# A change to a kernel

A Trainium2 kernel in Tile for eight cores. Each change is traced through the code before it is run; then its result is given, and at the end why.

## The inputs

From the reference program:

~~~python
kernel_name = 'mk_xattn_seq_d1_seqx_r2_6139e0'
~~~

The reference program's inputs, by name, type and shape, before any split over the cores:

~~~text
x: bfloat16 [4, 1024, 512]
ctx_1024: bfloat16 [4, 1024, 512]
L0_xattn_qkv_w: bfloat16 [1536, 512]
L0_xattn_sa_out_w: bfloat16 [512, 512]
L0_xattn_sa_out_b: bfloat16 [512]
L0_xattn_r_w1: bfloat16 [128, 512]
L0_xattn_r_b1: bfloat16 [128]
L0_xattn_r_w2: bfloat16 [1, 128]
L0_xattn_r_b2: bfloat16 [1]
L0_xattn_ca_in_w: bfloat16 [1536, 512]
L0_xattn_ca_in_b: bfloat16 [1536]
L0_xattn_ca_out_w: bfloat16 [512, 512]
L0_xattn_ca_out_b: bfloat16 [512]
L0_xattn_ff_w1: bfloat16 [2048, 512]
L0_xattn_ff_b1: bfloat16 [2048]
L0_xattn_ff_w2: bfloat16 [512, 2048]
L0_xattn_ff_b2: bfloat16 [512]
L0_xattn_n1_g: bfloat16 [512]
L0_xattn_n1_b: bfloat16 [512]
L0_xattn_n2_g: bfloat16 [512]
L0_xattn_n2_b: bfloat16 [512]
L0_xattn_n3_g: bfloat16 [512]
L0_xattn_n3_b: bfloat16 [512]
~~~

## The kernel

This version passes the check below. Lines that stand in the diff are not repeated here, as marked.

~~~python
from contextlib import ExitStack
import concourse.bass as bass
import concourse.tile as tile
from concourse import mybir
from concourse.kernels.custom_comms.mesh import tile_mesh_allgather_device
F32 = mybir.dt.float32
BF = mybir.dt.bfloat16
ACTF = mybir.ActivationFunctionType
ALU = mybir.AluOpType
ENG = mybir.EngineType
EPS = 1e-5
P = "L0_xattn_"
def input_shard_spec():
    return {"ctx_1024": (("core_a", "core_b"), None, None)}
class Fillers:
    def __init__(self):
        self.gens = []
        self.tick = 0
    def add(self, gen, front=False):
        ent = [gen, 0]
        if front:
            ent.append(True)
            n = sum(1 for e in self.gens if len(e) > 2)
            self.gens.insert(n, ent)
        else:
            self.gens.append(ent)
        return ent
    def _step(self, ent):
        try:
            d = next(ent[0])
            ent[1] = self.tick + (d or 0)
            return True
        except StopIteration:
            self.gens.remove(ent)
            return False
    def pull(self, n=1):
        for _ in range(n):
            self.tick += 1
            for ent in list(self.gens):
                if ent[1] >= self.tick:
                    continue
                if self._step(ent):
                    break
    def ensure(self, ent):
        while ent in self.gens:
            self.tick += 1
            self._step(ent)
def kernel(tc, ins, outs):
    nc = tc.nc
    out = outs[0]
    x = ins["x"]
    ctx = ins["ctx_1024"]
    W = {k[len(P):]: v for k, v in ins.items() if k.startswith(P)}
    pid = nc.partition_id()
    bidx = pid // 2
    h = pid % 2
    with ExitStack() as es:
        cp = es.enter_context(tc.tile_pool(name="cp", bufs=1))
        wk = es.enter_context(tc.tile_pool(name="wk", bufs=3))
        scp = es.enter_context(tc.tile_pool(name="scp", bufs=3, space=bass.MemoryType.PSUM))
        mmp = es.enter_context(tc.tile_pool(name="mmp", bufs=2, space=bass.MemoryType.PSUM))
        def sc_tile(dt=F32):
# ... lines 63 to 69 stand in the diff
            for j, hh in ((0, h), (1, 1 - h)):
                nc.sync.dma_start(out=xall[:, s0:s1, j, :],
                                  in_=xv[bass.ds(bidx, 1), bass.ds(hh, 1)][0, 0][:, s0:s1, :])
        def wT(name, rows, r0=0, tname=None):
            src = W[name]
# ... lines 75 to 134 stand in the diff
            mv = wk.tile([128, n, 2], F32, name="mv" + name, tag="mv%d" % n)
            for i, s in enumerate(srcs):
                nc.vector.bn_stats(out=st[:, i, :], in_=s)
            for i in range(n):
                nc.vector.bn_aggr(out=mv[:, i, :], in_=st[:, i, :])
            ve = wk.tile([128, n], F32, name="ve" + name, tag="ve%d" % n)
            nc.vector.tensor_scalar(out=ve[:], in0=mv[:, :, 1], scalar1=EPS, scalar2=None, op0=ALU.add)
            rs = wk.tile([128, n], F32, name="rs" + name, tag="rs%d" % n)
            nc.gpsimd.tensor_tensor(out=rs[:], in0=ve[:], in1=mhalf[:, 0:n], op=ALU.pow)
            return mv, rs
        def normalize(dst, src, mv, rs, i):
            nc.vector.tensor_scalar(out=dst, in0=src, scalar1=mv[:, i, 0:1], scalar2=rs[:, i:i + 1],
                                    op0=ALU.subtract, op1=ALU.mult)
        KT = cp.tile([128, 4, 8, 128], BF, name="KT")
        QT = cp.tile([128, 4, 4, 128], BF, name="QT")
        Va = cp.tile([128, 8, 16, 33], BF, name="Va")
        VM = cp.tile([128, 8, 528], BF, name="VM")
        KcT = cp.tile([128, 4, 1024], BF, name="KcT")
        QcT = cp.tile([128, 4, 4, 128], BF, name="QcT")
# ... lines 154 to 177 stand in the diff
                for j in range(2):
                    nc.tensor.transpose(pt[:, (dc * 2 + j) * 128:(dc * 2 + j + 1) * 128],
# ... lines 180 to 186 stand in the diff
                    nc.vector.tensor_scalar(out=xT[:, dc], in0=src, scalar1=g1[:, dc:dc + 1],
                                            scalar2=b1n[:, dc:dc + 1], op0=ALU.mult, op1=ALU.add)
            yield 1
            for op in range(2):
                ps = ps_of()
                for o2 in range(2):
                    oc = 2 * op + o2
                    for dc in range(4):
                        nc.tensor.matmul(ps[:, o2 * 256:o2 * 256 + 256], lhsT=wkT[:, dc, oc * 128:(oc + 1) * 128],
# ... lines 196 to 205 stand in the diff
                for dc in range(4):
                    nc.tensor.matmul(ps[:, oc * 128:oc * 128 + 128], lhsT=wqT[:, dc, oc * 128:(oc + 1) * 128],
                                     rhs=xT[:, dc, 0, :], start=dc == 0, stop=dc == 3)
            nc.vector.tensor_copy(out=QT[:, :, s, :], in_=ps[:, 0:512].rearrange("p (a b) -> p a b", a=4))
            yield 0
            for j in range(2):
                pos = 2 * s + j
                ps = ps_of()
# ... lines 214 to 223 stand in the diff
        usc = cp.tile([128, 4], F32, name="usc")
        def hilo(src, n, name):
            t = cp.tile([128, n, 2, 16], BF, name="hl" + name)
            l = cp.tile([128, n, 16], F32, name="hll" + name)
            nc.vector.tensor_copy(out=t[:, :, 0, :], in_=src)
            nc.vector.tensor_tensor(out=l[:], in0=src, in1=t[:, :, 0, :], op=ALU.subtract)
# ... lines 230 to 236 stand in the diff
                                           op0=ALU.mult, op1=ALU.mult)
            wts = cp.tile([128, 2, 8, 4], BF, name="wts")
            nc.vector.memset(wts[:], 0.0)
            hi = cp.tile([128, 2, 8], BF, name="hi")
            lo = cp.tile([128, 2, 8], F32, name="lo")
            nc.vector.tensor_copy(out=hi[:], in_=rw[:])
            nc.vector.tensor_tensor(out=lo[:], in0=rw[:], in1=hi[:], op=ALU.subtract)
            for b in range(2):
                pr = slice(64 * b, 64 * b + 64)
                nc.vector.tensor_copy(out=wts[pr, :, :, b], in_=hi[pr])
                nc.vector.tensor_copy(out=wts[pr, :, :, 2 + b], in_=lo[pr])
            ps = mm_tile()
            v = ps[:, 0:128].rearrange("p (c t k) -> p c t k", c=4, t=8)
            first = True
            for dc in range(4):
                for t in range(8):
# ... lines 253 to 259 stand in the diff
            nc.vector.tensor_copy(out=xb[:].rearrange("p a b c -> p (a b c)"), in_=ps[:, 0:128])
# ... lines 261 to 268 stand in the diff
            for oc in range(4):
                for dc in range(4):
                    nc.tensor.matmul(ps[:, oc * 32:oc * 32 + 32], lhsT=wkT[:, dc, oc * 128:(oc + 1) * 128],
                                     rhs=xbh[:, dc, :, :], start=dc == 0, stop=dc == 3)
            brs = cp.tile([128, 4, 2, 16], F32, name="brs")
            nc.vector.tensor_copy(out=brs[:].rearrange("p a b c -> p (a b c)"), in_=ps[:, 0:128])
            br = cp.tile([128, 4, 16], F32, name="br")
            nc.vector.tensor_tensor(out=br[:], in0=brs[:, :, 0, :], in1=brs[:, :, 1, :], op=ALU.add)
            brh = hilo(br[:], 4, "b")
            yield 1
            ps = mm_tile()
            for oc in range(4):
                nc.tensor.matmul(ps[:, 0:32], lhsT=rw1T[:, oc, :], rhs=brh[:, oc, :, :], start=oc == 0, stop=oc == 3)
            hds = cp.tile([128, 32], F32, name="hds")
# ... lines 283 to 294 stand in the diff
            nc.vector.scalar_tensor_tensor(out=rr[:], in0=rsb[:, 0:16], scalar=rb2[:], in1=rsb[:, 16:32],
                                           op0=ALU.add, op1=ALU.add)
            nc.vector.tensor_scalar(out=rr[:], in0=rr[:], scalar1=0.0, scalar2=None, op0=ALU.is_gt)
            kt = cp.tile([128, 4, 2], F32, name="kt")
            for b in range(2):
                pr = slice(64 * b, 64 * b + 64)
                nc.vector.tensor_copy(out=kt[pr].rearrange("p a b -> p (a b)"),
                                      in_=rr[pr, :].rearrange("p (t b) -> p t b", b=2)[:, :, b])
            kd = cp.tile([128, 4], F32, name="kd")
            nc.vector.tensor_tensor(out=kd[:], in0=kt[:, :, 1], in1=kt[:, :, 0], op=ALU.subtract)
            nc.vector.tensor_scalar(out=kd[:], in0=kd[:], scalar1=hcol[:], scalar2=None, op0=ALU.mult)
            nc.vector.tensor_tensor(out=kpos[:, :, 0], in0=kt[:, :, 0], in1=kd[:], op=ALU.add)
            nc.vector.tensor_tensor(out=kpos[:, :, 1], in0=kt[:, :, 1], in1=kd[:], op=ALU.subtract)
            nc.vector.tensor_scalar(out=nkeep[:], in0=kpos[:, :, 0], scalar1=-1.0, scalar2=1.0, op0=ALU.mult, op1=ALU.add)
# ... lines 309 to 319 stand in the diff
                    nc.gpsimd.tensor_tensor(out=VS[:, s], in0=VS[:, s], in1=VS[:, s - 1], op=ALU.add)
        def g_U(s):
# ... lines 322 to 328 stand in the diff
            nc.vector.tensor_scalar(out=U[:], in0=ps[:], scalar1=usc[:, s:s + 1], scalar2=None, op0=ALU.mult)
            yield 0
        def g_crossK(oc):
            for half in range(2):
                ps = mm_tile()
# ... lines 334 to 351 stand in the diff
                for i in range(4):
                    pr = slice(32 * i, 32 * i + 32)
                    lhsT = KT[pr, t, pos, :] if phase == 0 else KcT[pr, t, pos * 128:(pos + 1) * 128]
                    q = (QT if phase == 0 else QcT)[pr, t, s, :]
                    o = (i % 2) * 512 + jj * 128
                    nc.tensor.matmul(tiles[i // 2][:, o:o + 128], lhsT=lhsT, rhs=q, start=True, stop=True,
                                     tile_position=(32 * i, 0), skip_group_check=True)
            sc = 512.0 ** -0.5 if phase == 0 else 32.0 ** -0.5
# ... lines 360 to 373 stand in the diff
        U_t = {}
        def pv(phase, s, t, batches):
            accT = mm_tile()
            acc = accT[:, 0:132].rearrange("p (b c) -> p b c", b=4)
            first = True
            n = sum(len(b[0]) for b in batches)
            for i in range(4):
                k = 0
# ... lines 382 to 388 stand in the diff
                        first = False
            if (phase, s) not in attn_t:
                attn_t[phase, s] = wk.tile([128, 512], BF, name="attn", tag="a1", bufs=5)
            attn = attn_t[phase, s]
            den = denall[:, phase, s, 4 * t:4 * t + 4]
            rec = wk.tile([128, 4], F32, name="rec", tag="rec")
            av = attn[:, 128 * t:128 * t + 128].rearrange("p (a b) -> p a b", a=4)
            rb = rec[:].unsqueeze(2).to_broadcast([128, 4, 32])
            if phase == 0:
                nc.vector.tensor_scalar(out=den, in0=acc[:, :, 32], scalar1=nkeep[:, s:s + 1], scalar2=None, op0=ALU.add)
                nc.vector.reciprocal(out=rec[:], in_=den)
                nc.vector.tensor_scalar(out=rec[:], in0=rec[:], scalar1=kpos[:, s, 0:1], scalar2=None, op0=ALU.mult)
                tmp = wk.tile([128, 4, 32], F32, name="tmpa", tag="tmpa")
                nc.vector.tensor_tensor(out=tmp[:], in0=acc[:, :, 0:32], in1=rb, op=ALU.mult)
                nc.gpsimd.tensor_tensor(out=av, in0=tmp[:],
                                        in1=U_t[s][:, 128 * t:128 * t + 128].rearrange("p (a b) -> p a b", a=4), op=ALU.add)
            else:
                nc.vector.tensor_copy(out=den, in_=acc[:, :, 32])
                nc.vector.reciprocal(out=rec[:], in_=den)
                nc.vector.tensor_tensor(out=av, in0=acc[:, :, 0:32], in1=rb, op=ALU.mult)
        def transp4(src, g=None, b=None):
# ... lines 410 to 416 stand in the diff
                for dc in range(4):
                    nc.vector.tensor_scalar(out=o[:, dc, :], in0=pt[:, dc * 128:dc * 128 + 128],
                                            scalar1=g[:, dc:dc + 1], scalar2=b[:, dc:dc + 1], op0=ALU.mult, op1=ALU.add)
            return o
        def proj_res(phase, s, aT, w):
            ps = mm_tile()
# ... lines 423 to 440 stand in the diff
            for oc in range(4):
                for dc in range(4):
                    nc.tensor.matmul(ps[:, oc * 128:oc * 128 + 128], lhsT=cqT[:, dc, oc * 128:(oc + 1) * 128],
                                     rhs=yT[:, dc, :], start=dc == 0, stop=dc == 3)
            nc.vector.tensor_tensor(out=QcT[:, :, s, :], in0=ps[:].rearrange("p (a b) -> p a b", a=4),
                                    in1=cibf[:, 0:4].unsqueeze(2).to_broadcast([128, 4, 128]), op=ALU.add)
            yield 0
        ov = out.rearrange("b (s j p) d -> b s p j d", j=2, p=128)
        def g_chain1(s, last):
# ... lines 450 to 460 stand in the diff
                    fc = 4 * fq + f
                    for dc in range(4):
                        nc.tensor.matmul(ps[:, f * 128:f * 128 + 128], lhsT=f1T[:, dc, fc * 128:(fc + 1) * 128],
                                         rhs=yT[:, dc, :], start=dc == 0, stop=dc == 3)
                for f in range(4):
                    fc = 4 * fq + f
                    if last and f % 2:
                        nc.scalar.activation(out=hT[:, fc, :], in_=ps[:, f * 128:f * 128 + 128], func=ACTF.Relu,
                                             bias=fb1[:, fc:fc + 1])
                    else:
                        nc.vector.tensor_scalar(out=hT[:, fc, :], in0=ps[:, f * 128:f * 128 + 128],
                                                scalar1=fb1[:, fc:fc + 1], scalar2=0.0, op0=ALU.add, op1=ALU.max)
                yield 0
            for lo, hi in ((0, 8), (8, 16)) if not last else ((0, 16),):
                ps = mm_tile()
                for fc in range(lo, hi):
                    nc.tensor.matmul(ps[:], lhsT=hT[:, fc, :], rhs=f2T[:, fc, :], start=fc == lo, stop=fc == hi - 1)
                if hi < 16:
                    nc.vector.tensor_tensor(out=res[:, s, :], in0=ps[:], in1=res[:, s, :], op=ALU.add)
                    yield 0
            ofin = wk.tile([128, 512], BF, name="ofin", tag="a1", bufs=5)
            nc.vector.tensor_tensor(out=ofin[:], in0=ps[:], in1=res[:, s, :], op=ALU.add)
            every = wk.tile([128, 8, 512], BF, name="every", tag="big8", bufs=2)
            tile_mesh_allgather_device(tc, every[:], ofin[:], "R p f -> S p R f", replica_groups=[list(range(8))])
            for b in range(4):
# ... lines 486 to 508 stand in the diff
        chains0 = {}
        def flush_pv():
            phase, s, t, bs = pend.pop(0)
            if phase == 0 and t == 0:
# ... lines 513 to 521 stand in the diff
            if t == 3:
                if phase == 0:
                    chains0[s] = F.add(g_chain0(s), front=True)
                else:
                    F.add(g_chain1(s, s == 3), front=True)
        for gi, (phase, s, t) in enumerate(groups):
            if phase == 0 and t == 0 and s:
                F.ensure(projs[s])
            if phase == 1:
                if t == 0:
                    while any(p[0] == 0 and p[1] <= s for p in pend):
                        flush_pv()
                    F.ensure(chains0[s])
                if s == 0:
                    F.ensure(crossK[t])
            if gi == 4:
                crossV = F.add(g_crossV())
                crossK = [F.add(g_crossK(oc)) for oc in range(4)]
            if phase == 1 and s == 0 and t == 0:
                F.ensure(crossV)
            poss = list(range(2 * s + 2)) if phase == 0 else list(range(8))
            chunks = [poss[i:i + 4] for i in range(0, len(poss), 4)]
            bs = []
            for ci, ch in enumerate(chunks):
                bs.append(batch(phase, s, t, ch))
                if ci == 0:
                    lag = 3 if gi < 4 else 1
                    k = 0
                    while len(pend) >= lag and k < 2:
                        flush_pv()
                        k += 1
                F.pull(1)
            if phase == 1 or s < 2:
                F.pull(1)
            pend.append((phase, s, t, bs))
        while pend:
            flush_pv()
        while F.gens:
            F.pull(1)
~~~

## The check

Each version is built for the chip and then run in the instruction-level simulator with its race detector on. The run must end, and the outputs must be finite and agree with the reference within bounds. A version can fail by a data race, a semaphore race, a deadlock, NaN or inf, wrong values, a read of memory that it has not written, or a refusal by the build. The simulator fills memory that was never written with NaN and refuses most reads of bytes that still belong to an earlier tile. Tile gives a tile its slot at its first write; tiles of one tag take their slots in the order in which the code first writes them, while other ready work may be reordered; a deadlock over slots is found when the kernel is built.

## Change 1, to the kernel above

~~~diff
--- before.py
+++ after.py
@@ -63,7 +63,7 @@
             return scp.tile([128, 1024 if dt == F32 else 2048], dt, tag="sc", name="sc")
         def mm_tile(dt=F32):
             return mmp.tile([128, 512 if dt == F32 else 1024], dt, tag="mm", name="mm")
-        es.enter_context(tc.manual_schedule(engines={ENG.PE, ENG.Activation, ENG.SP}))
+        es.enter_context(tc.manual_schedule(engines={ENG.PE, ENG.Activation, ENG.SP, ENG.DVE, ENG.Pool}))
         xall = wk.tile([128, 4, 2, 512], BF, name="xall", tag="big8", bufs=2)
         xv = x.rearrange("b (s j p) d -> b j p s d", j=2, p=128)
         def load_x(s0, s1):
@@ -75,60 +75,80 @@
             t = cp.tile([128, src.shape[1] // 128, rows], BF, name=tname or name)
             nc.sync.dma_start_transpose(out=t[:], in_=src[r0:r0 + rows, :])
             return t
+        prow = cp.tile([64, 128], BF, name="prow")
+        ROWS = [("n1_g", 4), ("n1_b", 4), ("r_b1", 1), ("r_w2", 1), ("n2_g", 4), ("n2_b", 4), ("n3_g", 4),
+                ("n3_b", 4), ("ca_in_b", 12), ("ff_b1", 16)]
+        col = {}
+        o = 0
+        for name, n in ROWS:
+            src = W[name] if name != "r_w2" else W[name][0]
+            nc.scalar.dma_start(out=prow[o:o + n, :], in_=src.rearrange("(c p) -> c p", p=128))
+            col[name] = (o, n)
+            o += n
+        NP = o
+        rb2b = cp.tile([128, 1], BF, name="rb2b")
+        nc.scalar.dma_start(out=rb2b[:], in_=W["r_b2"][0:1].partition_broadcast(128))
+        def brow(name, lo, n):
+            t = cp.tile([128, n], BF, name=name + "_b%d" % lo)
+            nc.sync.dma_start(out=t[:], in_=W[name][lo:lo + n].partition_broadcast(128))
+            return t
         load_x(0, 1)
         wkT = wT("qkv_w", 512, 512, "wkT")
         wqT = wT("qkv_w", 512, 0, "wqT")
+        wvT = wT("qkv_w", 512, 1024, "wvT")
+        load_x(1, 2)
         x0 = wk.tile([128, 8, 512], BF, name="x0", tag="big8", bufs=2)
-        nc.sync.dma_start(out=x0[:], in_=x[0].rearrange("(t p) d -> p t d", p=128))
-        load_x(1, 4)
-        wvT = wT("qkv_w", 512, 1024, "wvT")
+        x0v = x[0].rearrange("(t p) d -> p t d", p=128)
+        for q in range(2):
+            nc.sync.dma_start(out=x0[:, 4 * q:4 * q + 4, :], in_=x0v[:, 4 * q:4 * q + 4, :])
+        load_x(2, 4)
         rw1T = wT("r_w1", 128)
         ctxT = cp.tile([128, 4, 1024], BF, name="ctxT")
         nc.sync.dma_start_transpose(out=ctxT[:], in_=ctx[0])
         cvT = wT("ca_in_w", 512, 1024, "cvT")
+        sob = brow("sa_out_b", 0, 512)
         soT = wT("sa_out_w", 512)
         ckT = wT("ca_in_w", 512, 512, "ckT")
+        cob = brow("ca_out_b", 0, 512)
         cqT = wT("ca_in_w", 512, 0, "cqT")
         coT = wT("ca_out_w", 512)
+        fb2 = brow("ff_b2", 0, 512)
         f1T = wT("ff_w1", 2048)
         f2T = wT("ff_w2", 512)
-        def colb(eng, name, n):
-            tb = cp.tile([128, n], BF, name=name + "_cb")
-            eng.dma_start(out=tb[:], in_=W[name].rearrange("(c p) -> p c", p=128))
-            return tb
-        def cast(tb, n, name):
-            t = cp.tile([128, n], F32, name=name)
-            nc.vector.tensor_copy(out=t[:], in_=tb[:])
-            return t
-        g1b, b1b = colb(nc.scalar, "n1_g", 4), colb(nc.scalar, "n1_b", 4)
-        rb1b = colb(nc.scalar, "r_b1", 1)
-        rw2b = cp.tile([128, 1], BF, name="rw2b")
-        nc.scalar.dma_start(out=rw2b[:], in_=W["r_w2"].rearrange("a b -> b a"))
-        rb2b = cp.tile([128, 1], BF, name="rb2b")
-        nc.scalar.dma_start(out=rb2b[:], in_=W["r_b2"][0:1].partition_broadcast(128))
-        ones = cp.tile([128, 128], BF, name="ones")
+        ones = cp.tile([128, 512], BF, name="ones")
         nc.vector.memset(ones[:], 1.0)
         mhalf = cp.tile([128, 8], F32, name="mhalf")
         nc.vector.memset(mhalf[:], -0.5)
+        hc = cp.tile([128, 2], F32, name="hc")
+        nc.vector.memset(hc[:, 0:1], 0.0)
+        nc.vector.memset(hc[:, 1:2], 1.0)
         ident = cp.tile([128, 128], BF, name="ident")
-        nc.gpsimd.affine_select(out=ident[:], in_=ones[:], pattern=[[1, 128]], compare_op=ALU.is_equal,
+        nc.gpsimd.affine_select(out=ident[:], in_=ones[:, 0:128], pattern=[[1, 128]], compare_op=ALU.is_equal,
                                 fill=0.0, base=0, channel_multiplier=-1)
         msk = cp.tile([128, 2, 128], BF, name="msk")
-        nc.gpsimd.affine_select(out=msk[:, 0, :], in_=ones[:], pattern=[[1, 128]], compare_op=ALU.is_ge,
+        nc.gpsimd.affine_select(out=msk[:, 0, :], in_=ones[:, 0:128], pattern=[[1, 128]], compare_op=ALU.is_ge,
                                 fill=0.0, base=0, channel_multiplier=-1)
         ii = cp.tile([128, 4], F32, name="ii")
         nc.gpsimd.iota(ii[:], pattern=[[256, 4]], base=1, channel_multiplier=1, allow_small_or_imprecise_dtypes=True)
-        hc = cp.tile([128, 2], F32, name="hc")
-        nc.vector.memset(hc[:, 0:1], 0.0)
-        nc.vector.memset(hc[:, 1:2], 1.0)
         hcol = cp.tile([128, 1], F32, name="hcol")
         nc.vector.tensor_copy(out=hcol[:], in_=hc[:, bass.ds(h, 1)])
-        nc.vector.tensor_scalar(out=msk[:, 1, :], in0=ones[:], scalar1=hcol[:], scalar2=None, op0=ALU.mult)
+        nc.vector.tensor_scalar(out=msk[:, 1, :], in0=ones[:, 0:128], scalar1=hcol[:], scalar2=None, op0=ALU.mult)
         rowinv = cp.tile([128, 4], F32, name="rowinv")
         nc.vector.scalar_tensor_tensor(out=rowinv[:], in0=hcol[:].to_broadcast([128, 4]), scalar=128.0, in1=ii[:],
                                        op0=ALU.mult, op1=ALU.add)
         nc.vector.reciprocal(out=rowinv[:], in_=rowinv[:])
-        g1, b1n = cast(g1b, 4, "g1"), cast(b1b, 4, "b1n")
+        warm = sc_tile()
+        for i in range(8):
+            nc.tensor.matmul(warm[:, 0:512], lhsT=ones[:, 0:128], rhs=ones[:], start=True, stop=True)
+        par = cp.tile([128, NP], F32, name="par")
+        pp = mm_tile(BF)
+        nc.tensor.transpose(pp[:, 0:NP], prow[0:NP, :], ident[0:NP, 0:NP])
+        nc.vector.tensor_copy(out=par[:], in_=pp[:, 0:NP])
+        def pc(name):
+            return par[:, col[name][0]:col[name][0] + col[name][1]]
+        g1, b1n, rb1, rw2 = pc("n1_g"), pc("n1_b"), pc("r_b1"), pc("r_w2")
+        g2, b2n, g3, b3n = pc("n2_g"), pc("n2_b"), pc("n3_g"), pc("n3_b")
+        cibf, fb1 = pc("ca_in_b"), pc("ff_b1")
         def ln_stats(srcs, name):
             n = len(srcs)
             st = wk.tile([128, n, 6], F32, name="st" + name, tag="st%d" % n)
@@ -154,24 +174,48 @@
         Vc = cp.tile([128, 8, 16, 33], BF, name="Vc")
         res = cp.tile([128, 4, 512], F32, name="res")
         denall = cp.tile([128, 2, 4, 16], F32, name="denall")
-        xns = []
-        def ln1(s):
+        nc.gpsimd.memset(Va[:, :, :, 32:33], 1.0)
+        def evac(eng, dst, src):
+            if eng == 0:
+                nc.vector.tensor_copy(out=dst, in_=src)
+            else:
+                nc.scalar.copy(out=dst, in_=src)
+        xns = {}
+        def g_ln1(s):
             mv, rs = ln_stats([xall[:, s, j, :] for j in range(2)], "l1%d" % s)
-            xn = wk.tile([128, 2, 512], BF, name="xn", tag="xn", bufs=3)
+            yield 2
+            if s % 2 == 0:
+                xns[s // 2] = wk.tile([128, 2, 2, 512], BF, name="xn", tag="w4", bufs=2)
+            xn = xns[s // 2]
             for j in range(2):
-                normalize(xn[:, j, :], xall[:, s, j, :], mv, rs, j)
-            xns.append(xn)
-        ln1(0)
-        mv0, rs0 = ln_stats([x0[:, i, :] for i in range(8)], "r")
-        nc.gpsimd.memset(Va[:, :, :, 32:33], 1.0)
-        for s in range(1, 4):
-            ln1(s)
-        def brow(name, lo, n):
-            t = cp.tile([128, n], BF, name=name + "_b%d" % lo)
-            nc.gpsimd.dma_start(out=t[:], in_=W[name][lo:lo + n].partition_broadcast(128))
-            return t
+                normalize(xn[:, s % 2, j, :], xall[:, s, j, :], mv, rs, j)
+            yield 1
+        rst = {}
+        def g_rstats():
+            st = cp.tile([128, 4, 6], F32, name="rst")
+            mv0 = cp.tile([128, 8, 2], F32, name="mv0")
+            sq = cp.tile([128, 2, 4], F32, name="rsq")
+            for i in range(4):
+                junk = wk.tile([128, 512], BF, name="junk", tag="a1", bufs=5)
+                nc.scalar.activation(out=junk[:], in_=x0[:, i, :], func=ACTF.Copy, accum_out=sq[:, 0, i:i + 1])
+                junk2 = wk.tile([128, 512], BF, name="junk", tag="a1", bufs=5)
+                nc.scalar.activation(out=junk2[:], in_=x0[:, i, :], func=ACTF.Square, accum_out=sq[:, 1, i:i + 1])
+                nc.vector.bn_stats(out=st[:, i, :], in_=x0[:, 4 + i, :])
+                nc.vector.bn_aggr(out=mv0[:, 4 + i, :], in_=st[:, i, :])
+                yield 0
+            nc.vector.tensor_scalar(out=sq[:], in0=sq[:], scalar1=1.0 / 512, scalar2=None, op0=ALU.mult)
+            nc.vector.tensor_copy(out=mv0[:, 0:4, 0], in_=sq[:, 0, :])
+            m2 = cp.tile([128, 4], F32, name="m2")
+            nc.vector.tensor_tensor(out=m2[:], in0=sq[:, 0, :], in1=sq[:, 0, :], op=ALU.mult)
+            nc.vector.tensor_tensor(out=mv0[:, 0:4, 1], in0=sq[:, 1, :], in1=m2[:], op=ALU.subtract)
+            ve = cp.tile([128, 8], F32, name="ve0")
+            nc.vector.tensor_scalar(out=ve[:], in0=mv0[:, :, 1], scalar1=EPS, scalar2=None, op0=ALU.add)
+            rs0 = cp.tile([128, 8], F32, name="rs0")
+            nc.gpsimd.tensor_tensor(out=rs0[:], in0=ve[:], in1=mhalf[:], op=ALU.pow)
+            rst["mv"], rst["rs"] = mv0, rs0
+            yield 2
         def g_proj(s, ps_of):
-            xn = xns[s]
+            xn = xns[s // 2][:, s % 2]
             xT = wk.tile([128, 4, 2, 128], BF, name="xT", tag="xT", bufs=2)
             pt = ps_of(BF)
             for dc in range(4):
@@ -180,7 +224,7 @@
                                         xn[:, j, dc * 128:(dc + 1) * 128], ident[:])
             for dc in range(4):
                 src = pt[:, dc * 256:(dc + 1) * 256].rearrange("p (a b) -> p a b", a=2)
-                if dc % 2 and s < 2:
+                if dc % 2:
                     nc.scalar.activation(out=xT[:, dc], in_=src, func=ACTF.Identity, scale=g1[:, dc:dc + 1],
                                          bias=b1n[:, dc:dc + 1])
                 else:
@@ -196,10 +240,7 @@
                                          rhs=xT[:, dc], start=dc == 0, stop=dc == 3)
                 dst = KT[:, 2 * op:2 * op + 2, 2 * s:2 * s + 2, :].rearrange("p a b c -> p a (b c)")
                 src = ps[:, 0:512].rearrange("p (a b) -> p a b", a=2)
-                if s == 0:
-                    nc.scalar.copy(out=dst, in_=src)
-                else:
-                    nc.vector.tensor_copy(out=dst, in_=src)
+                evac(1 if op else 0, dst, src)
                 yield 0
             ps = ps_of()
             for oc in range(4):
@@ -214,10 +255,7 @@
                 for dc in range(4):
                     nc.tensor.matmul(ps[:, 0:512], lhsT=xT[:, dc, j, :], rhs=wvT[:, dc, :], start=dc == 0, stop=dc == 3)
                 src = ps[:, 0:512].rearrange("p (a b) -> p a b", a=16)
-                if s == 0:
-                    nc.scalar.copy(out=Va[:, pos, :, 0:32], in_=src)
-                else:
-                    nc.vector.tensor_copy(out=Va[:, pos, :, 0:32], in_=src)
+                evac(1 - j, Va[:, pos, :, 0:32], src)
                 yield 0
         kpos = cp.tile([128, 4, 2], F32, name="kpos")
         nkeep = cp.tile([128, 4], F32, name="nkeep")
@@ -230,7 +268,9 @@
             nc.vector.tensor_copy(out=t[:, :, 1, :], in_=l[:])
             return t
         def g_router():
-            rb1, rw2, rb2 = cast(rb1b, 1, "rb1"), cast(rw2b, 1, "rw2"), cast(rb2b, 1, "rb2")
+            mv0, rs0 = rst["mv"], rst["rs"]
+            rb2 = cp.tile([128, 1], F32, name="rb2")
+            nc.vector.tensor_copy(out=rb2[:], in_=rb2b[:])
             rw = cp.tile([128, 2, 8], F32, name="rw")
             nc.vector.tensor_scalar(out=rw[:, 0, :], in0=rs0[:], scalar1=1.0 / 64, scalar2=None, op0=ALU.mult)
             nc.vector.scalar_tensor_tensor(out=rw[:, 1, :], in0=rw[:, 0, :], scalar=-1.0, in1=mv0[:, :, 0],
@@ -253,7 +293,7 @@
                     nc.tensor.matmul(v[:, dc, t, :], lhsT=x0[:, t, dc * 128:(dc + 1) * 128], rhs=wts[:, 0, t, :],
                                      start=first, stop=False, skip_group_check=True)
                     first = False
-                nc.tensor.matmul(ps[:, dc * 32:dc * 32 + 32], lhsT=ones[:],
+                nc.tensor.matmul(ps[:, dc * 32:dc * 32 + 32], lhsT=ones[:, 0:128],
                                  rhs=wts[:, 1].rearrange("p a b -> p (a b)"),
                                  start=False, stop=True, skip_group_check=True)
             xb = cp.tile([128, 4, 8, 4], F32, name="xb")
@@ -261,8 +301,8 @@
             xbs = cp.tile([128, 4, 8, 2], F32, name="xbs")
             nc.vector.tensor_tensor(out=xbs[:], in0=xb[:, :, :, 0:2], in1=xb[:, :, :, 2:4], op=ALU.add)
             xbf = xbs[:].rearrange("p a b c -> p a (b c)")
-            nc.vector.tensor_tensor(out=xbf, in0=xbf, in1=g1[:].unsqueeze(2).to_broadcast([128, 4, 16]), op=ALU.mult)
-            nc.vector.tensor_tensor(out=xbf, in0=xbf, in1=b1n[:].unsqueeze(2).to_broadcast([128, 4, 16]), op=ALU.add)
+            nc.vector.tensor_tensor(out=xbf, in0=xbf, in1=g1.unsqueeze(2).to_broadcast([128, 4, 16]), op=ALU.mult)
+            nc.vector.tensor_tensor(out=xbf, in0=xbf, in1=b1n.unsqueeze(2).to_broadcast([128, 4, 16]), op=ALU.add)
             xbh = hilo(xbf, 4, "x")
             yield 1
             ps = mm_tile()
@@ -283,12 +323,12 @@
             nc.vector.tensor_copy(out=hds[:], in_=ps[:, 0:32])
             hd = cp.tile([128, 1, 16], F32, name="hd")
             nc.vector.tensor_tensor(out=hd[:, 0, :], in0=hds[:, 0:16], in1=hds[:, 16:32], op=ALU.add)
-            nc.vector.tensor_scalar(out=hd[:, 0, :], in0=hd[:, 0, :], scalar1=rb1[:], scalar2=0.0, op0=ALU.add, op1=ALU.max)
-            nc.vector.tensor_scalar(out=hd[:, 0, :], in0=hd[:, 0, :], scalar1=rw2[:], scalar2=None, op0=ALU.mult)
+            nc.vector.tensor_scalar(out=hd[:, 0, :], in0=hd[:, 0, :], scalar1=rb1, scalar2=0.0, op0=ALU.add, op1=ALU.max)
+            nc.vector.tensor_scalar(out=hd[:, 0, :], in0=hd[:, 0, :], scalar1=rw2, scalar2=None, op0=ALU.mult)
             hdh = hilo(hd[:], 1, "h")
             yield 1
             ps = mm_tile()
-            nc.tensor.matmul(ps[:, 0:32], lhsT=ones[:], rhs=hdh[:, 0, :, :], start=True, stop=True)
+            nc.tensor.matmul(ps[:, 0:32], lhsT=ones[:, 0:128], rhs=hdh[:, 0, :, :], start=True, stop=True)
             rsb = cp.tile([128, 32], F32, name="rsb")
             nc.vector.tensor_copy(out=rsb[:], in_=ps[:, 0:32])
             rr = cp.tile([128, 16], F32, name="rr")
@@ -309,11 +349,16 @@
             nc.vector.tensor_tensor(out=usc[:], in0=nkeep[:], in1=rowinv[:], op=ALU.mult)
             yield 0
         VS = cp.tile([128, 3, 16, 32], BF, name="VS")
+        VMh = {}
         def mask_V(s):
             for j in range(2):
                 pos = 2 * s + j
                 nc.vector.tensor_scalar(out=VM[:, pos, :], in0=Va[:, pos].rearrange("p a b -> p (a b)"),
                                         scalar1=kpos[:, s, j:j + 1], scalar2=None, op0=ALU.mult)
+            t = wk.tile([128, 528], BF, name="VMh", tag="VMh", bufs=2)
+            nc.vector.tensor_scalar(out=t[:], in0=VM[:, 2 * s + 1, :], scalar1=hcol[:], scalar2=None, op0=ALU.mult)
+            VMh[s] = t
+            nc.gpsimd.tensor_tensor(out=res[:, s, :], in0=xall[:, s, 0, :], in1=sob[:], op=ALU.add)
             if s < 3:
                 nc.gpsimd.tensor_tensor(out=VS[:, s], in0=Va[:, 2 * s, :, 0:32], in1=Va[:, 2 * s + 1, :, 0:32], op=ALU.add)
                 if s:
@@ -322,7 +367,7 @@
             ps = mm_tile()
             nc.tensor.matmul(ps[:], lhsT=msk[:, 0, :], rhs=Va[:, 2 * s, :, 0:32], start=True, stop=False)
             if s:
-                nc.tensor.matmul(ps[:], lhsT=ones[:], rhs=VS[:, s - 1], start=False, stop=False)
+                nc.tensor.matmul(ps[:], lhsT=ones[:, 0:128], rhs=VS[:, s - 1], start=False, stop=False)
             nc.tensor.matmul(ps[:], lhsT=msk[:, 1, :], rhs=Va[:, 2 * s + 1, :, 0:32], start=False, stop=True)
             U = wk.tile([128, 512], BF, name="U", tag="U", bufs=2)
             U_t[s] = U
@@ -334,18 +379,28 @@
                 for dc in range(4):
                     nc.tensor.matmul(ps[:], lhsT=ckT[:, dc, oc * 128:(oc + 1) * 128],
                                      rhs=ctxT[:, dc, 512 * half:512 * half + 512], start=dc == 0, stop=dc == 3)
-                nc.vector.tensor_scalar(out=KcT[:, oc, 512 * half:512 * half + 512], in0=ps[:],
-                                        scalar1=cibf[:, 4 + oc:5 + oc], scalar2=None, op0=ALU.add)
+                dst, bk = KcT[:, oc, 512 * half:512 * half + 512], cibf[:, 4 + oc:5 + oc]
+                if half:
+                    nc.scalar.activation(out=dst, in_=ps[:], func=ACTF.Identity, bias=bk)
+                else:
+                    nc.vector.tensor_scalar(out=dst, in0=ps[:], scalar1=bk, scalar2=None, op0=ALU.add)
                 yield 0
+        cobv = cp.tile([128, 512], F32, name="cobv")
         def g_crossV():
             for k in range(8):
                 ps = mm_tile()
                 for dc in range(4):
                     nc.tensor.matmul(ps[:], lhsT=ctxT[:, dc, k * 128:(k + 1) * 128], rhs=cvT[:, dc, :],
                                      start=dc == 0, stop=dc == 3)
-                nc.vector.tensor_tensor(out=Vc[:, k, :, 0:32], in0=ps[:].rearrange("p (a b) -> p a b", a=16),
-                                        in1=bvb[:].rearrange("p (a b) -> p a b", a=16), op=ALU.add)
+                evac(k % 2, Vc[:, k, :, 0:32], ps[:].rearrange("p (a b) -> p a b", a=16))
                 yield 0
+            bvc = cp.tile([128, 4, 128], BF, name="bvc")
+            nc.vector.tensor_copy(out=bvc[:], in_=cibf[:, 8:12].unsqueeze(2).to_broadcast([128, 4, 128]))
+            ps = mm_tile()
+            for t in range(4):
+                nc.tensor.matmul(ps[:], lhsT=bvc[:, t, :], rhs=coT[:, t, :], start=t == 0, stop=t == 3)
+            nc.vector.tensor_tensor(out=cobv[:], in0=ps[:], in1=cob[:], op=ALU.add)
+            yield 0
         def batch(phase, s, t, poss):
             tiles = [sc_tile(), sc_tile()]
             for jj, pos in enumerate(poss):
@@ -360,14 +415,14 @@
             n = len(poss) * 128
             pts = []
             for i in range(2):
-                pt = wk.tile([128, 2, 4, 128], BF, name="pt", tag="pt", bufs=8)
+                pt = wk.tile([128, 2, 4, 128], BF, name="pt", tag="pt", bufs=9)
                 nc.scalar.activation(out=pt[:, :, 0:len(poss), :].rearrange("p a b c -> p a (b c)"),
                                      in_=tiles[i][:].rearrange("p (a b) -> p a b", a=2)[:, :, 0:n],
                                      func=ACTF.Exp, scale=sc)
                 if phase == 0 and poss[-1] == 2 * s + 1:
-                    w = pt[:, :, len(poss) - 2:len(poss), :]
-                    nc.vector.tensor_tensor(out=w, in0=w, in1=msk[:].unsqueeze(1).to_broadcast([128, 2, 2, 128]),
-                                            op=ALU.mult)
+                    w = pt[:, :, len(poss) - 2, :]
+                    nc.gpsimd.affine_select(out=w, in_=w, pattern=[[0, 2], [1, 128]], compare_op=ALU.is_ge,
+                                            fill=0.0, base=0, channel_multiplier=-1)
                 pts.append(pt)
             return poss, pts
         attn_t = {}
@@ -382,7 +437,12 @@
                 for poss, pts in batches:
                     for jj, pos in enumerate(poss):
                         hd_ = 4 * t + i
-                        rhs = VM[:, pos, hd_ * 33:hd_ * 33 + 33] if phase == 0 else Vc[:, pos, hd_, :]
+                        if phase:
+                            rhs = Vc[:, pos, hd_, :]
+                        elif pos == 2 * s + 1:
+                            rhs = VMh[s][:, hd_ * 33:hd_ * 33 + 33]
+                        else:
+                            rhs = VM[:, pos, hd_ * 33:hd_ * 33 + 33]
                         k += 1
                         nc.tensor.matmul(acc[:, i, :], lhsT=pts[i // 2][:, i % 2, jj, :], rhs=rhs,
                                          start=first, stop=k == n, skip_group_check=True)
@@ -410,7 +470,7 @@
             pt = mm_tile(BF)
             for dc in range(4):
                 nc.tensor.transpose(pt[:, dc * 128:dc * 128 + 128], src[:, dc * 128:dc * 128 + 128], ident[:])
-            o = wk.tile([128, 4, 128], BF, name="tr", tag="tr", bufs=4)
+            o = wk.tile([128, 4, 128], BF, name="tr", tag="tr", bufs=3)
             if g is None:
                 nc.vector.tensor_copy(out=o[:].rearrange("p a b -> p (a b)"), in_=pt[:, 0:512])
             else:
@@ -423,18 +483,21 @@
             for t in range(4):
                 nc.tensor.matmul(ps[:], lhsT=aT[:, t, :], rhs=w[:, t, :], start=t == 0, stop=t == 3)
             nc.vector.tensor_tensor(out=res[:, s, :], in0=ps[:], in1=res[:, s, :], op=ALU.add)
-        def lnorm(s, name, bias):
-            mv, rs = ln_stats([res[:, s, :]], name)
+        def ln_a(s, name):
+            return ln_stats([res[:, s, :]], name)
+        def ln_b(s, mvrs, bias):
             y = wk.tile([128, 512], BF, name="y", tag="a1", bufs=5)
-            normalize(y[:], res[:, s, :], mv, rs, 0)
+            normalize(y[:], res[:, s, :], mvrs[0], mvrs[1], 0)
             nc.gpsimd.tensor_tensor(out=res[:, s, :], in0=res[:, s, :], in1=bias[:], op=ALU.add)
             return y
         def g_chain0(s):
             aT = transp4(attn_t[0, s])
             yield 1
             proj_res(0, s, aT, soT)
-            y = lnorm(s, "l2", cob)
-            yield 3
+            mvrs = ln_a(s, "l2")
+            yield 1
+            y = ln_b(s, mvrs, cobv)
+            yield 1
             yT = transp4(y, g2, b2n)
             yield 1
             ps = mm_tile()
@@ -450,11 +513,13 @@
             aT = transp4(attn_t[1, s])
             yield 1
             proj_res(1, s, aT, coT)
-            y = lnorm(s, "l3", fb2)
-            yield 3
+            mvrs = ln_a(s, "l3")
+            yield 1
+            y = ln_b(s, mvrs, fb2)
+            yield 1
             yT = transp4(y, g3, b3n)
             yield 1
-            hT = wk.tile([128, 16, 128], BF, name="hT", tag="hT", bufs=2)
+            hT = wk.tile([128, 16, 128], BF, name="hT", tag="w4", bufs=2)
             for fq in range(4):
                 ps = sc_tile() if last and fq % 2 else mm_tile()
                 for f in range(4):
@@ -486,23 +551,20 @@
                 nc.sync.dma_start(out=ov[b, s], in_=every[:, 2 * b:2 * b + 2, :])
             yield 0
         F = Fillers()
+        F.ensure(F.add(g_ln1(0)))
         p0 = F.add(g_proj(0, sc_tile))
         F.ensure(p0)
-        router = F.add(g_router())
-        projs = [None] + [F.add(g_proj(s, mm_tile)) for s in range(1, 4)]
-        g2b, b2b = colb(nc.gpsimd, "n2_g", 4), colb(nc.gpsimd, "n2_b", 4)
-        g3b, b3b = colb(nc.gpsimd, "n3_g", 4), colb(nc.gpsimd, "n3_b", 4)
-        cib = colb(nc.gpsimd, "ca_in_b", 12)
-        fb1b = colb(nc.gpsimd, "ff_b1", 16)
-        sob = brow("sa_out_b", 0, 512)
-        cob = brow("ca_out_b", 0, 512)
-        fb2 = brow("ff_b2", 0, 512)
-        bvb = brow("ca_in_b", 1024, 512)
         nc.gpsimd.memset(Vc[:, :, :, 32:33], 1.0)
-        for s in range(4):
-            nc.gpsimd.tensor_tensor(out=res[:, s, :], in0=xall[:, s, 0, :], in1=sob[:], op=ALU.add)
-        g2, b2n, g3, b3n = cast(g2b, 4, "g2"), cast(b2b, 4, "b2n"), cast(g3b, 4, "g3"), cast(b3b, 4, "b3n")
-        cibf, fb1 = cast(cib, 12, "cibf"), cast(fb1b, 16, "fb1f")
+        lns = [None, F.add(g_ln1(1))]
+        rs_ = F.add(g_rstats())
+        lns += [F.add(g_ln1(2)), F.add(g_ln1(3))]
+        def g_seq(pre, mk):
+            for e in pre:
+                F.ensure(e)
+            yield from mk()
+        projs = [None, F.add(g_seq([lns[1]], lambda: g_proj(1, mm_tile)))]
+        router = F.add(g_seq([rs_], g_router))
+        projs += [F.add(g_seq([lns[s]], lambda s=s: g_proj(s, mm_tile))) for s in (2, 3)]
         groups = [(0, s, t) for s in range(4) for t in range(4)] + [(1, s, t) for s in range(4) for t in range(4)]
         pend = []
         crossV = crossK = None
@@ -513,9 +575,6 @@
                 F.ensure(router)
                 if s:
                     F.ensure(projs[s])
-                if s == 0:
-                    for ss in range(4):
-                        pass
                 mask_V(s)
                 F.ensure(F.add(g_U(s), front=True))
             pv(phase, s, t, bs)
~~~

### Trace

1. The hunks, in the diff's order.
 - `manual_schedule` now also covers `ENG.DVE` and `ENG.Pool`.
 - Parameter vectors go as rows into `prow` [64,128]. One PE transpose through an mm slot makes `par` [128,54]. `brow` moves to SP, `x0` loads in two halves, `ones` grows to 512 columns, and a `warm` sc tile takes eight matmuls.
 - `ln1` becomes `g_ln1`, with xn in tag "w4" (bufs 2). `g_rstats` is new (8 junk tiles in "a1", plus `sq`, `mv0`, `rs0`).
 - `g_proj` evacuations alternate between engines. The router takes its inputs from `rst`, `rb1` and `rw2`.
 - `mask_V` adds `VMh` (bufs 2) and the write of `res`. `crossK` and `crossV` change evacuation, and `crossV` gains a last step that writes `cobv`.
 - "pt" goes to 9 bufs, with an `affine_select` on Pool. `pv` reads `VMh`. "tr" goes to 3 bufs, hT moves to "w4".
 - `lnorm` splits into `ln_a` and `ln_b`, and chain0 passes `cobv` instead of `cob`.
 - The driver adds `g_seq` and new ensures.

2. Parameter rows. 4+4+1+1+4+4+4+4+12+16 = 54 = NP, within 64. `prow[0:NP, :]` reads only written rows. `pp[:, 0:NP]` is bf16 like its input, with an even count of 54 at unit step, so the paired 2-byte writes the Trainium skill's PSUM page describes stay aligned. `par` is SBUF fp32, so `g1[:, dc:dc + 1]` and `rb1` are legal scalar operands. `cibf` columns 4..7 and 8..11 are the K and V biases. Closed by `nc.vector.tensor_copy(out=par[:], in_=pp[:, 0:NP])`.

3. Warm tile. An sc tile is 4 KiB, two banks. `warm[:, 0:512]` fills one bank and each matmul has `start=True`. The tile is never read, so nothing depends on its values. 3 sc slots take 6 banks and 2 mm slots take 2, eight in all.

4. With five engines in program order, can a slot wait on a later instruction?
 - "w4": xns[0] and xns[1] fill both slots. Their last readers are projs 1 and 3, ensured before phase 1, and hT starts only in chain1.
 - "pt": at gi=3 three pending groups hold 6, and the new batch makes 8. At gi=4 it is again 6+2 before two flushes. 9 suffices.
 - "VMh": s=2 reuses the slot of s=0, whose `pv` calls are flushed earlier.
 - "xT": proj1 runs from start to end inside `F.ensure(projs[1])` at gi=4, so no third xT is opened while it lives.
 - "tr": each chain holds one tile at a time, and earlier chains stand ahead in the list.
 No cycle appears in these.

5. Nested ensures. `g_seq` runs `F.ensure(e)` on its first step. Could `g_ln1(3)` reach `xn = xns[s // 2]` before `g_ln1(2)` made xns[1]? By pulls, ln2 precedes ln3 with the same delay. proj3 can be reached only once proj2 has started, and proj2 ensures ln2. The key exists. `rst["mv"]` is set before `g_rstats` ends, and the router ensures it.

6. Router statistics. `sq` row 0 holds sums and row 1 sums of squares. After the scale by 1/512, `mv0[:, 0:4, 1]` is E[x²]−m². Rows 4..7 come from `bn_aggr`. All eight columns of `mv0` are written before `ve` reads them. The ScalarE tables page of the Trainium skill says the accumulator adds the fp32 results, so the bf16 junk output does not enter the sum.

7. Mask. For poss ending in 2s+1, index `len(poss) - 2` is position 2s. `pattern=[[0, 2], [1, 128]]` with `channel_multiplier=-1` keeps q ≥ k, as `msk[:, 0]` did. The factor `hcol` for position 2s+1 moves into `VMh`, column 32 included, so numerator and denominator both carry it. `pt` is SBUF, legal for Pool. `VMh[s]` is written in `mask_V(s)`, before `pv(0, s, 0)`.

8. `res`. `mask_V(s)` writes `res[:, s, :]` from `xall` and `sob`. The first later access is `proj_res(0, s, ...)` in chain0(s), which is added after `pv(0, s, 3)`. `sob` is loaded at the start. Closed.

9. `cobv`: who writes it before its first read? The only write printed is the last step of `g_crossV`, after its loop of eight k steps: `nc.vector.tensor_tensor(out=cobv[:], in0=ps[:], in1=cob[:], op=ALU.add)`. The first read is `y = ln_b(s, mvrs, cobv)` in chain0(0), whose Pool instruction is `in0=res[:, s, :], in1=bias[:]`. The earlier bias `cob` was filled by a DMA from DRAM and needed no step of crossV.

10. The order by hand.
 - gi=0..2 flush nothing: `lag` is 3 and pend reaches 3 only after gi=2. gi=3 flushes (0,0,0).
 - gi=4: `crossV = F.add(g_crossV())` appends to the back, behind any remaining projs. The flushes are (0,0,1) and (0,0,2), then 2 pulls.
 - gi=5: the flush of (0,0,3) runs `chains0[s] = F.add(g_chain0(s), front=True)`, so chain0(0) becomes first in the list. (0,1,0) is flushed too, ensuring the router, projs[1] and g_U, none of which needs crossV.
 - With pulls T, T+1 in gi=5, T+2, T+3 in gi=6 and T+4 in gi=7: step 1 (transp4) at T, step 2 (`proj_res`, `ln_a`) at T+2, step 3 (`ln_b`) at T+4. Each `yield 1` lets one other step in. Ticks added by other ensures only bring the chain forward.
 - crossV can have had at most the 2 pulls of gi=4 plus T+1 and T+3, so 4 steps, even if proj2 and proj3 took none. It needs 9 to write `cobv`.

11. Could something force crossV earlier? `F.ensure(crossV)` stands under `if phase == 1 and s == 0 and t == 0`, gi=16. chain0(0) has no ensure of it; its lines from `transp4` to `ln_b` are all printed. So at gi=7 the Pool add is traced with `cobv` unwritten, on every core. Tracking dependencies in program order cannot make a read wait for a write that comes later in the code; the later write is ordered after the read. So nothing moves the write ahead.

12. Remaining places. `crossK` bias `cibf[:, 4 + oc:5 + oc]` and `bvc` from columns 8:12 are written early through `par`. Folding the V bias into `cobv` is algebraically right, because attention weights sum to one and `coT` is then applied. The `Vc` memset of column 32 precedes every `Vc` use. None of these fails.

13. Weighing. Slots, masks, row counts and engine operands hold. The early read of `cobv` in chain0(0) is certain on every schedule: at most 4 of 9 needed steps precede it. Forecast: the version fails by reading a tile that was never written. If the simulator let it through, the NaN fill would reach `res`. A build-time complaint about a tile without a slot is the lesser alternative.

Verdict before the run: it reads memory that it has not written, or goes out of bounds (chance of passing: 4 in 100).

### Result

The version read memory that it had not written, or went out of bounds.

~~~text
concourse.bass_interp.WorkerFailure: Worker process crashed during simulation: 1 (exit code 1), 2 (exit code 1), 3 (exit code 1), 4 (exit code 1), 5 (exit code 1), 6 (exit code 1), 7 (exit code 1), 8 (exit code 1)
Worker 1 raised RuntimeError: Attempt to read data for sbuf tensor cobv_214 (id: 47) accessed memory that's uninitialized
(The other workers' errors are in this exception's `raised`, and on stderr.)
~~~

## Trying a fix

Steps 9 to 11 found this fault. `cobv_214` in worker 1's message is the tile `cobv`, read by the Pool add of `ln_b(0, mvrs, cobv)` while `g_crossV` is at most four steps into the nine that it needs. The patch supplies the write by itself, in chain0(0), just before that read.

~~~diff
--- before.py
+++ after.py
@@ -395,4 +395,5 @@
                 evac(k % 2, Vc[:, k, :, 0:32], ps[:].rearrange("p (a b) -> p a b", a=16))
                 yield 0
+        def make_cobv():
             bvc = cp.tile([128, 4, 128], BF, name="bvc")
             nc.vector.tensor_copy(out=bvc[:], in_=cibf[:, 8:12].unsqueeze(2).to_broadcast([128, 4, 128]))
@@ -401,5 +402,4 @@
                 nc.tensor.matmul(ps[:], lhsT=bvc[:, t, :], rhs=coT[:, t, :], start=t == 0, stop=t == 3)
             nc.vector.tensor_tensor(out=cobv[:], in0=ps[:], in1=cob[:], op=ALU.add)
-            yield 0
         def batch(phase, s, t, poss):
             tiles = [sc_tile(), sc_tile()]
@@ -497,4 +497,6 @@
             mvrs = ln_a(s, "l2")
             yield 1
+            if s == 0:
+                make_cobv()
             y = ln_b(s, mvrs, cobv)
             yield 1
~~~

`make_cobv` needs only `par`, `cob` and `coT`, all issued at the start, and is traced before the first `ln_b`. chain0(0) stands ahead of every later chain. Its one mm tile is taken and evacuated between two yields, so no slot is held, and no space is added. What remains is a second fault that the first one hid, in the collective under manual Pool order or in the numbers. Chance of passing: 85 in 100.

The patched version passed the check.

The pass confirms that `cobv` is written before its first read and that no second fault stops the patched version, which was not run on a chip. The patch cures the fault: the write is traced in the same step as the read, just ahead of it. It gives up pulling the bias work as filler, so PE and DVE meet it inside chain0(0). Straight code before the group loop would also do.

## Why change 1 failed

The code and Tile's tracking decide it together: the fillers emit instructions in pull order, and a tracked dependency orders a read only behind writes already emitted, so `ln_b` cannot wait for a later step of `g_crossV`. Before the change these lines were protected because the bias was `cob`, whose DMA was issued in straight code ahead of the group loop. A chip, not run, would be harmed too: the add would put leftover SBUF bytes into `res`, which feeds the outputs.

The trace in hindsight. Steps 9 to 11 decided it, and the recount stays within their bound of at most four steps of nine. Step 11 found the right missing ensure: only gi=16 has it. Step 12 words one thing loosely: only the `cibf` columns are written early through `par`, while `bvc` itself was written in the ninth step of `g_crossV`. The pass of the patched version, which keeps the slots, masks, `par` rows, `VMh` and the V-bias folding, settles in the simulator the doubts closed in steps 2 to 8 and 12.

To carry over. When a tile is written inside a lazily pulled generator and read outside it, look for an ensure of the writer ahead of the first reader; without one, count the pulls before that reader to see whether the write is already emitted.
